# A change to a kernel

A Trainium2 kernel in raw Bass. Each change is traced through the code before it is run; then its result is given, and at the end why.

## The inputs

From the reference program:

~~~python
kernel_name = 'mk_decoder_postln_d1_seqx_r4_8e2ea2'
~~~

The reference program's inputs, by name, type and shape:

~~~text
x: float32 [32, 256, 256]
ctx_1024: float32 [32, 77, 256]
L0_attn_w_qkv: float32 [256, 768]
L0_attn_b_qkv: float32 [768]
L0_attn_w_proj: float32 [256, 256]
L0_attn_b_proj: float32 [256]
L0_xattn_w_q: float32 [256, 1024]
L0_xattn_w_k: float32 [256, 1024]
L0_xattn_w_v: float32 [256, 1024]
L0_xattn_w_o: float32 [1024, 256]
L0_ffn_k0: bool [512, 1024]
L0_ffn_k1: bool [1024, 1024]
L0_ffn_k2: bool [1024, 256]
L0_ffn_s0: float32 []
L0_ffn_s1: float32 []
L0_ffn_s2: float32 []
~~~

## The kernel

This version passes the check below. Parts that the changes do not touch are left out, as marked.

~~~python
from contextlib import ExitStack
import concourse.bass as bass
from concourse import mybir
F32 = mybir.dt.float32
F32R = mybir.dt.float32r
F16 = mybir.dt.float16
BF16 = mybir.dt.bfloat16
U8 = mybir.dt.uint8
ALU = mybir.AluOpType
ACT = mybir.ActivationFunctionType
AX_X = mybir.AxisListType.X
P = 128
# ... lines 13 to 15 left out
def nth(i, per, k):
    return i * per + k
def decoder_layer(nc, x, ctx, w_qkv, b_qkv, w_proj, b_proj, w_q, w_k, w_v, w_o, k0, k1, k2, s0, s1, s2, out):
    B, S, D = x.shape
    SK = ctx.shape[1]
    H = 16
    HD = D // H
    XD = w_q.shape[1] // H
    F = k1.shape[0]
    KD = D // P
    TB = S // P
    NP = H // 2
    KX = w_q.shape[1] // P
    KF = F // P
# ... lines 30 to 32 left out
    ROW_M = 3 * HD
    KST = ROW_M + 1
    NQ = D // HD // 2
    with ExitStack() as stack:
        def sb(name, shape, dt):
            return stack.enter_context(nc.sbuf_tensor(name, shape, dt))
        def sem(name):
            return stack.enter_context(nc.semaphore(name))
        wqkv_h = sb("wqkv_h", [P, KD, 3 * D], F32R)
        wqkv_l = sb("wqkv_l", [P, KD, 3 * D], F32R)
# ... lines 43 to 46 left out
        wk = sb("wk", [P, KD, H * XD], F32)
        wv = sb("wv", [P, KD, H * XD], F32)
        wo_h = sb("wo_h", [P, KX, D], F32R)
        wo_l = sb("wo_l", [P, KX, D], F32R)
        w0 = sb("w0", [P, KD, F], F16)
        w1 = sb("w1", [P, KF, F], F16)
# ... lines 53 to 56 left out
        ident = sb("ident", [P, P], F32)
# ... lines 58 to 65 left out
        x_in = sb("x_in", [P, TB, D], F32)
        xb = sb("xb", [P, TB, D], F32)
        xt_h = sb("xt_h", [P, KD, S], F32R)
        xt_l = sb("xt_l", [P, KD, S], F32R)
        low = sb("low", [P, KX, S], F32R)
        q2_l = low
        high = sb("high", [P, KX, S], F32R)
# ... lines 73 to 79 left out
        qk_h = probs_flat[:, 0:4 * S].bitcast(F32R).rearrange("p (m t) -> p m t", m=4)
        qk_l = probs_flat[:, 4 * S:8 * S].bitcast(F32R).rearrange("p (m t) -> p m t", m=4)
        o_h = sb("o_h", [P, KD, S], F32R)
        o_l = sb("o_l", [P, KD, S], F32R)
        x1 = sb("x1", [P, TB, D], F32)
        c_in = sb("c_in", [SK, D], F32)
        ct = sb("ct", [P, KD, SK + 1], F32)
# ... lines 87 to 90 left out
        o_raw = o2[:, 0:4, :]
# ... lines 92 to 94 left out
        x2 = sb("x2", [P, TB, D], F32)
        x2t_h = sb("x2t_h", [P, KD, S], F16)
        x2t_l = sb("x2t_l", [P, KD, S], F16)
        r0_h = sb("r0_h", [P, KF, S], F16)
        r0_l = sb("r0_l", [P, KF, S], F16)
        r1_h = sb("r1_h", [P, KF, S], F16)
        r1_l = sb("r1_l", [P, KF, S], F16)
# ... lines 102 to 107 left out
        neg_max = head_rows[0:H, :]
        neg_max2 = head_rows
        inv_h = head_rows
        stats = sb("stats", [P, 3, TB, 6], F32)
        mv = sb("mv", [P, 3, TB, 2], F32)
        var_eps = sb("var_eps", [P, 3, TB], F32)
        rstd = sb("rstd", [P, 3, TB], F32)
        ps = stack.enter_context(nc.psum_tensor("ps", [P, 8, 512], F32))
        w_in = [sem(f"w_in{n}") for n in range(4)]
        wkv_in = sem("wkv_in")
        kb_in = sem("kb_in")
        small_in = sem("small_in")
        x_loaded = sem("x_loaded")
        c_loaded = sem("c_loaded")
        q_stacked = sem("q_stacked")
        k_stacked = sem("k_stacked")
        max_stacked = sem("max_stacked")
        o_packed = sem("o_packed")
        stored = sem("stored")
        const_pool = sem("const_pool")
        const_dve = sem("const_dve")
        w_high = sem("w_high")
        w_low = sem("w_low")
        w_bin = sem("w_bin")
        coef = sem("coef")
        pe_xt, pe_qk, pe_v, pe_x2t, pe_ct, pe_k2, pe_v2 = (sem("pe_" + n) for n in "xt qk v x2t ct k2 v2".split())
        pe_sq, pe_mt, pe_st, pe_pv, pe_pj, pe_x1t = (sem("pe_" + n) for n in "sq mt st pv pj x1t".split())
        pe_q2, pe_sq2, pe_mt2, pe_st2, pe_pv2, pe_iv, pe_wo = (
            sem("pe_" + n) for n in "q2 sq2 mt2 st2 pv2 iv wo".split())
        pe_z0, pe_z1, pe_z2 = (sem("pe_" + n) for n in "z0 z1 z2".split())
        a_xt, a_qk, a_x2t, a_ct, a_k2, a_v2, a_nm, a_p, a_o, a_oh, a_x1t, a_q2, a_nm2, a_p2, a_o2, a_ih, a_o2h, a_r0, a_r1 = (
            sem("a_" + n) for n in "xt qk x2t ct k2 v2 nm p o oh x1t q2 nm2 p2 o2 ih o2h r0 r1".split())
        d_xt, d_qk, d_v, d_x2t, d_k2, d_v2, d_mx, d_rc, d_on, d_ol, d_y1, d_x1, d_x1t, d_q2, d_mx2, d_is, d_il = (
            sem("d_" + n) for n in "xt qk v x2t k2 v2 mx rc on ol y1 x1 x1t q2 mx2 is il".split())
        d_o2, d_o2l, d_y2, d_x2, d_r0, d_r1, d_y3, d_out = (
            sem("d_" + n) for n in "o2 o2l y2 x2 r0 r1 y3 out".split())
        d_bn = [sem(f"d_bn{n}") for n in range(3)]
        d_ag = [sem(f"d_ag{n}") for n in range(3)]
        g_xb, g_p = sem("g_xb"), sem("g_p")
        passed_dve, passed_pool = sem("passed_dve"), sem("passed_pool")
        g_ve = [sem(f"g_ve{n}") for n in range(3)]
        g_rs = [sem(f"g_rs{n}") for n in range(3)]
# ... lines 150 to 152 left out
        def column_pieces(n, stage, dst):
            if n:
                return [(stage, dst[:])]
            pieces = [(stage[:, :, 2 * D:], dst[:, :, 2 * D:])]
            for kk in range(KD):
                for m in range(2 * KD):
                    src = stage[:, kk, (m // 2) * D:(m // 2 + 1) * D].rearrange("p (n e d) -> p e d n", e=2, d=HD)
# ... lines 160 to 167 stand in the diff
        kb1 = probs[:].rearrange("p a b -> p (a b)").bitcast(U8).rearrange("p (k n) -> p k n", k=KF)
        o2_flat = o2[:].rearrange("p a b -> p (a b)")
        stage_qkv = o2_flat[:, 0:KD * 3 * D].rearrange("p (k n) -> p k n", k=KD)
        stage_p = o2_flat[:, KD * 3 * D:].rearrange("p (k n) -> p k n", k=KD)
        stage_q = o2_flat.rearrange("p (k n) -> p k n", k=KD)
        stage_o = probs_flat.rearrange("p (k n) -> p k n", k=KX)
        split = ((stage_qkv, wqkv_h, wqkv_l), (stage_p, wp_h, wp_l), (stage_q, wq_h, wq_l), (stage_o, wo_h, wo_l))
        @block.sync
        def _(sp):
            sp.dma_start(x_in[:], x[0].rearrange("(b p) d -> p b d", p=P)).then_inc(x_loaded, 16)
            sp.dma_start(c_in[:], ctx[0]).then_inc(c_loaded, 16)
            sp.dma_start(stage_qkv, w_qkv.rearrange("(k p) n -> p k n", p=P)).then_inc(w_in[0], 16)
            sp.dma_start(stage_p, w_proj.rearrange("(k p) n -> p k n", p=P)).then_inc(w_in[1], 16)
            for m in range(2 * KD):
                src = b_qkv[(m // 2) * D:(m // 2 + 1) * D].rearrange("(p e d) -> e d p", e=2, d=HD)[m % 2]
                sp.dma_start(bias_qk[:, m:m + 1], src, allow_slow_non_contiguous=True).then_inc(small_in, 16)
            for b in range(TB):
                sp.dma_start(bias_v[:, b, :], b_qkv[2 * D:3 * D].partition_broadcast(P)).then_inc(small_in, 16)
# ... lines 186 to 191 left out
            sp.dma_start(wk[:], w_k.rearrange("(k p) n -> p k n", p=P)).then_inc(wkv_in, 16)
# ... lines 193 to 198 left out
            def load(j):
                sp.wait_ge(pe_xt, nth(j, 1, 0))
                sp.wait_ge(g_xb, nth(j, 1, 0))
                sp.wait_ge(pe_ct, nth(j, 1, 0))
                sp.dma_start(x_in[:], x_rows[bass.ds(j * S, S), :].rearrange("(b p) d -> p b d", p=P))\
                  .then_inc(x_loaded, 16)
                sp.dma_start(c_in[:], ctx_rows[bass.ds(j * SK, SK), :]).then_inc(c_loaded, 16)
            def head_stacks(j):
                sp.wait_ge(a_qk, nth(j, 4, 4))
                sp.dma_start(qk_d[0], qk_h.bitcast(F32)).then_inc(qk_saved, 16)
                sp.wait_ge(d_qk, nth(j, 4, 4))
                sp.dma_start(qk_d[1], qk_l.bitcast(F32)).then_inc(qk_saved, 16)
                sp.wait_ge(qk_saved, nth(j, 32, 32))
                for dst, at, both, one, done in ((q_st, 0, HD, 0, q_stacked), (k_st, KD, 0, 2 * HD, k_stacked)):
                    for e in range(2):
                        src = qk_d[:, :, at + e, :].rearrange("a (d p) t -> (a d) p t", p=NP)
                        r = 64 * e + both
                        sp.dma_start(dst[r:r + 2 * HD, :, :].bitcast(F32), src).then_inc(done, 16)
                        r = 64 * e + one
                        sp.dma_start(dst[r:r + HD, :, :].bitcast(F32), src[0:HD]).then_inc(done, 16)
            def attention(i, first, f, more=True):
                if more:
                    load(i + 1)
                sp.wait_ge(a_nm, nth(i, 1, 1))
                sp.wait_ge(q_stacked, nth(i, 64, 64))
                for e in range(2):
                    sp.dma_start(q_st[64 * e + ROW_M:64 * e + ROW_M + 1, :, :].bitcast(F32),
# ... lines 226 to 236 stand in the diff
                    head_stacks(i + 1)
            def store(f):
                sp.wait_ge(d_out, nth(f, 2, 2))
# ... lines 240 to 243 left out
            with sp.Fori(1, B - 1) as i:
                attention(i, False, i - 1)
            attention(B - 1, False, B - 2, more=False)
            store(B - 1)
            sp.wait_ge(stored, 16 * B)
        @block.gpsimd
        def _(pool):
            pool.memset(ident[:], 0.0).then_inc(const_pool, 1)
# ... lines 252 to 260 left out
            pool.affine_select(out=head_row[:], in_=head_row[:], compare_op=ALU.is_equal, fill=0.0, base=0,
                               pattern=[[-1, 4], [-32, 4], [0, SK + 1]], channel_multiplier=1).then_inc(const_pool, 1)
# ... lines 263 to 270 left out
            def biased(j):
                pool.wait_ge(x_loaded, nth(j, 16, 16))
                pool.tensor_tensor(xb[:], x_in[:], bias_p[:], ALU.add).then_inc(g_xb, 1)
            def attention(i, first, f, more=True):
                for n in range(NP):
                    pool.wait_ge(a_p, nth(i, NP, n + 1))
# ... lines 277 to 286 left out
            def inverse_deviation(n, i):
                pool.wait_ge(d_ag[n], nth(i, 2, 2))
                pool.sem_inc(passed_pool, 1)
                pool.tensor_scalar(var_eps[:, n, :], mv[:, n, :, 1], EPS, None, ALU.add).then_inc(g_ve[n], 1)
# ... lines 291 to 294 left out
            with pool.Fori(1, B - 1) as i:
                attention(i, False, i - 1)
            attention(B - 1, False, B - 2, more=False)
            inverse_deviation(2, B - 1)
        @block.scalar
        def _(act):
            for n, (stage, high_part, _) in enumerate(split):
                act.wait_ge(w_in[n], 16)
                pieces = column_pieces(n, stage, high_part)
                for src, dst in pieces:
# ... lines 305 to 341 stand in the diff
                        act.wait_ge(pe_pv, nth(i, NP, n - 1))
                    b = 4 + 2 * (n % 2)
                    act.activation(pr[:, n % 2, :, :], ps[:, b:b + 2, P:512], ACT.Exp, scale=SELF_SCALE)\
                       .then_inc(a_p, 1)
                    if n in (5, NP - 1):
                        m = n // 6
                        act.wait_ge(pe_pv, nth(i, NP, 4 * m + 4))
                        act.activation(o_raw[:, 2 * m:2 * m + 2, :], ps[:, 2 + m, :], ACT.Copy).then_inc(a_o, 1)
# ... lines 350 to 356 stand in the diff
                act.activation(o_h[:, 1, :], o_c[:, 1, :], ACT.Copy).then_inc(a_oh, 1)
                act.wait_ge(pe_x1t, nth(i, 1, 1))
                act.activation(xt_h[:], ps[:, 6, :], ACT.Copy).then_inc(a_x1t, 1)
                for u in range(4):
                    act.wait_ge(pe_q2, nth(i, 4, u + 1))
                    act.activation(q2_h[:, 2 * u:2 * u + 2, :], ps[:, 6 + u % 2, :], ACT.Copy).then_inc(a_q2, 1)
                act.wait_ge(pe_mt2, nth(i, 1, 1))
                act.activation(neg_max2[:], ps[:, 2, 0:S], ACT.Copy, scale=-1.0).then_inc(a_nm2, 1)
                if more:
                    transposed_x(i + 1)
                for u in range(5):
                    if u < 4:
                        for e in range(2):
                            act.wait_ge(pe_st2, nth(i, 8, 2 * u + e + 1))
                            if u >= 2:
# ... lines 372 to 382 stand in the diff
                    queries_keys(i + 1, 1)
                for u in range(4):
                    act.wait_ge(d_o2, nth(i, 4, u + 1))
                    act.activation(high[:, 2 * u:2 * u + 2, :], o2[:, 2 * u:2 * u + 2, :], ACT.Copy)\
                       .then_inc(a_o2h, 1)
            def transposed_x2(f):
                act.wait_ge(pe_x2t, nth(f, 1, 1))
                act.activation(x2t_h[:], ps[:, 3, :], ACT.Copy).then_inc(a_x2t, 1)
            transposed_x(0)
            queries_keys(0, 0)
            queries_keys(0, 1)
            attention(0, True, None)
            with act.Fori(1, B - 1) as i:
                attention(i, False, i - 1)
# ... lines 397 to 405 stand in the diff
            dve.memset(v[:], 1.0).then_inc(const_dve, 1)
            dve.memset(kbd_h[:].bitcast(F32), 0.0).then_inc(const_dve, 1)
            dve.memset(row_max2[:], 0.0).then_inc(const_dve, 1)
# ... lines 409 to 431 left out
            dve.tensor_tensor(w0[:], kb0[:, 0:KD, :], kb0[:, KD:2 * KD, :], ALU.subtract).then_inc(w_bin, 1)
            dve.tensor_scalar(w1[:], kb1, ffn_coef[:, 1:2], ffn_coef[:, 2:3], ALU.mult, ALU.add).then_inc(w_bin, 1)
            dve.tensor_scalar(w2[:], kb2, 2.0, -1.0, ALU.mult, ALU.add).then_inc(w_bin, 1)
            dve.wait_ge(w_bin, 1)
            dve.tensor_scalar(w0[:], w0[:], ffn_coef[:, 0:1], None, ALU.mult).then_inc(w_bin, 1)
# ... lines 437 to 441 left out
            def layer_norm_stats(n, y, i):
                for b in range(TB):
                    dve.bn_stats(stats[:, n, b, :], y[:, b, :]).then_inc(d_bn[n], 1)
                for b in range(TB):
                    dve.wait_ge(d_bn[n], nth(i, 2, b + 1))
                    dve.sem_inc(passed_dve, 1)
                    dve.bn_aggr(mv[:, n, b, :], stats[:, n, b, :]).then_inc(d_ag[n], 1)
            def layer_norm_apply(n, dst, y, done, i):
                dve.wait_ge(g_rs[n], nth(i, 1, 1))
# ... lines 451 to 459 stand in the diff
                bank = 4 + h % 4
                for b, keys in enumerate((slice(0, P), slice(S, 2 * S))):
                    k = 2 * h + b
                    width = (b + 1) * P
                    if not (isinstance(i, int) and i == 0 and k < 4):
                        dve.wait_ge(d_mx, nth(i, 2 * H, k - 3))
                    dve.sem_inc(passed_dve, 1)
                    dve.tensor_tensor_reduce(out=junk[:, h % 2, b * P:b * P + width], in0=ps[:, bank, keys],
                                             in1=causal[:, b * P:b * P + width], scale=1.0, scalar=LOWEST,
                                             op0=ALU.add, op1=ALU.max, accum_out=row_max[:, b, h:h + 1])\
                       .then_inc(d_mx, 1)
            def transposed_x(j):
                dve.wait_ge(a_xt, nth(j, 1, 1))
                dve.tensor_tensor(xt_l[:].rearrange("p a b -> p (a b)"), ps[:, 3, :],
# ... lines 474 to 489 stand in the diff
            def self_output_low(i, m):
                dve.wait_ge(a_oh, nth(i, 2, m + 1))
                dve.tensor_tensor(o_l[:, m, :], o_c[:, m, :], o_h[:, m, :].bitcast(F32), ALU.subtract).then_inc(d_ol, 1)
            def attention(i, first, f, first_f=False, more=True):
                for n in range(2):
                    for e in range(2):
# ... lines 496 to 521 stand in the diff
                dve.tensor_copy(v2[:, 512:1024], ps[0:SK, 7, :]).then_inc(d_v2, 1)
                dve.wait_ge(pe_pj, nth(i, 1, 1))
                dve.tensor_tensor(x1[:].rearrange("p a b -> p (a b)"), ps[:, 4, :],
                                  xb[:].rearrange("p a b -> p (a b)"), ALU.add).then_inc(d_y1, 1)
                dve.wait_ge(d_y1, nth(i, 1, 1))
                layer_norm_stats(0, x1, i)
                layer_norm_apply(0, x1, x1, d_x1, i)
                dve.wait_ge(a_x1t, nth(i, 1, 1))
                dve.tensor_tensor(xt_l[:].rearrange("p a b -> p (a b)"), ps[:, 6, :],
                                  xt_h[:].rearrange("p a b -> p (a b)").bitcast(F32), ALU.subtract).then_inc(d_x1t, 1)
                for u in range(5):
                    if u < 4:
                        dve.wait_ge(a_q2, nth(i, 4, u + 1))
                        dve.tensor_tensor(q2_l[:, 2 * u:2 * u + 2, :].rearrange("p a b -> p (a b)"), ps[:, 6 + u % 2, :],
                                          q2_h[:, 2 * u:2 * u + 2, :].rearrange("p a b -> p (a b)").bitcast(F32),
                                          ALU.subtract).then_inc(d_q2, 1)
                    if u >= 1:
                        for t in (2 * u - 2, 2 * u - 1):
                            dve.wait_ge(pe_sq2, nth(i, KX, t + 1))
                            at = 64 * (t % 2) + t // 2
                            dve.tensor_reduce(row_max2[:, :, at:at + 33:32],
                                              ps[:, 4 + t % 2, :].rearrange("p (b e k) -> p b e k", b=2, e=2)[:, :, :, 0:SK],
                                              AX_X, ALU.max).then_inc(d_mx2, 1)
                if more:
                    transposed_x(i + 1)
                if not first:
                    ffn_sum(f, first_f)
# ... lines 549 to 553 left out
                if more:
                    queries_keys(i + 1, 0)
                    queries_keys(i + 1, 1)
                for u in range(5):
# ... lines 558 to 562 left out
                    if u < 2 and more:
                        queries_keys(i + 1, u + 2)
                    if u >= 1:
                        dve.wait_ge(a_o2h, nth(i, 4, u))
                        dve.tensor_tensor(low[:, 2 * u - 2:2 * u, :], o2[:, 2 * u - 2:2 * u, :],
                                          high[:, 2 * u - 2:2 * u, :].bitcast(F32), ALU.subtract).then_inc(d_o2l, 1)
# ... lines 569 to 575 stand in the diff
                layer_norm_apply(1, x2, x2, d_x2, i)
            def transposed_x2(f):
                dve.wait_ge(a_x2t, nth(f, 1, 1))
                dve.tensor_tensor(x2t_l[:].rearrange("p a b -> p (a b)"), ps[:, 3, :],
                                  x2t_h[:].rearrange("p a b -> p (a b)"), ALU.subtract).then_inc(d_x2t, 1)
            def ffn_sum(f, first_f):
                if not first_f:
                    dve.wait_ge(stored, nth(f, 16, 0))
                for b in range(TB):
                    dve.wait_ge(pe_z2, nth(f, 2, b + 1))
                    dve.scalar_tensor_tensor(y3[:, b, :], ps[:, b, 0:D], ffn_coef[:, 3:4], x2[:, b, :],
                                             ALU.mult, ALU.add).then_inc(d_y3, 1)
                dve.wait_ge(d_y3, nth(f, 2, 2))
# ... lines 589 to 592 left out
            for m in range(4):
                queries_keys(0, m)
            self_values(0)
            attention(0, True, None)
            attention(1, False, 0, first_f=True)
            with dve.Fori(2, B - 1) as i:
                attention(i, False, i - 1)
# ... lines 600 to 608 stand in the diff
        def _(pe):
            pe.wait_ge(const_pool, 14)
# ... lines 611 to 614 left out
            def transposes(src, bank, i, done):
                for kk in range(KD):
                    for b in range(TB):
# ... lines 618 to 626 stand in the diff
            def tokens_by_weights(dst, a_h, a_l, b, w_h, w_l, cols, blocks):
                rows = slice(b * P, (b + 1) * P)
                for kk in range(blocks):
                    for n, (a, w) in enumerate(((a_h, w_h), (a_l, w_h), (a_h, w_l))):
# ... lines 631 to 662 stand in the diff
                    pe.wait_ge(d_r1, nth(f, 4, 4))
                rows = slice(b * P, (b + 1) * P)
                for kk in range(KF):
                    pe.matmul(ps[:, b, 0:D], r1_h[:, kk, rows], w2[:, kk, :], start=kk == 0, stop=False)
                    last = pe.matmul(ps[:, b, 0:D], r1_l[:, kk, rows], w2[:, kk, :], start=False, stop=kk == KF - 1)
                last.then_inc(pe_z2, 1)
            def transposed_x2(f):
                pe.wait_ge(d_x2, nth(f, 2, 2))
                transposes(x2, 3, f, pe_x2t)
            def scores_by_query(i, h):
                if h >= 4:
                    pe.wait_ge(d_mx, nth(i, 2 * H, 2 * (h - 3)))
                rows = slice(64 * (h % 2), 64 * (h % 2) + ROW_M)
                for b in range(TB):
                    last = pe.matmul(ps[:, 4 + h % 4, b * S:(b + 1) * S], q_st[rows, h // 2, b * P:(b + 1) * P],
                                     k_st[rows, h // 2, :], start=True, stop=True)
                last.then_inc(pe_sq, 1)
            def scores_by_key(i, n):
                if n >= 2:
                    pe.wait_ge(a_p, nth(i, NP, n - 1))
                for e in range(2):
                    rows = slice(64 * e, 64 * e + KST)
# ... lines 685 to 688 left out
            def values(i, n):
                pe.wait_ge(g_p, nth(i, NP, n + 1))
                for e in range(2):
# ... lines 692 to 694 left out
                    rows = slice(32 * j, 32 * j + 32)
# ... lines 696 to 700 left out
            def cross_scores_by_query(i, t):
                if t >= 2:
                    pe.wait_ge(d_mx2, nth(i, KX, t - 1))
# ... lines 704 to 707 left out
            def cross_scores_by_key(i, u):
                if u >= 2:
                    pe.wait_ge(a_p2, nth(i, 8, 2 * u - 2))
                for e in range(2):
                    rows = slice(64 * e, 64 * e + 64)
                    for t in (2 * u, 2 * u + 1):
                        dst = ps[0:SK, 4 + 2 * (u % 2) + e, (t % 2) * S:(t % 2 + 1) * S]
# ... lines 715 to 720 left out
            def cross_values(i, u):
# ... lines 722 to 724 left out
                for t in (2 * u, 2 * u + 1):
                    for e in range(2):
                        p = probs[0:SK, 2 * (u % 2) + e, (t % 2) * S:(t % 2 + 1) * S]
                        pe.matmul(ps[64 * e:64 * e + 64, 2, (t % 2) * S:(t % 2 + 1) * S],
                                  v2[:, (2 * t + e) * XD:(2 * t + e + 1) * XD], p, start=True, stop=True)
                for t in (2 * u, 2 * u + 1):
                    for e in range(2):
                        p = probs[0:SK, 2 * (u % 2) + e, (t % 2) * S:(t % 2 + 1) * S]
                        j = (2 * t + e) % 4
# ... lines 734 to 750 stand in the diff
                if u >= 2:
                    pe.wait_ge(d_o2, nth(i, 4, u - 1))
                for t in (2 * u, 2 * u + 1):
                    dst = ps[:, 2 + u % 2, (t % 2) * S:(t % 2 + 1) * S]
                    seam = (2 * t + 1) * (SK + 1)
                    pair = head_row[:].rearrange("p u j k -> p (u j k)")[:, seam - XD:seam + XD]
# ... lines 757 to 804 stand in the diff
                                         start=kk == 0, stop=kk == KD - 1)
                    last.then_inc(pe_v2, 1)
                pe.wait_ge(a_oh, nth(i, 2, 2))
                pe.wait_ge(d_ol, nth(i, 2, 2))
                for b in range(TB):
                    last = tokens_by_weights(ps[:, 4, b * D:(b + 1) * D], o_h, o_l, b, wp_h, wp_l, slice(0, D), KD)
# ... lines 811 to 821 stand in the diff
                    if u < 4:
                        if u >= 2:
# ... lines 824 to 853 stand in the diff
                spread_inverse(i, 0)
                spread_inverse(i, 1)
                if more:
# ... lines 857 to 875 stand in the diff
            with pe.Fori(2, B - 1) as i:
                attention(i, False, i - 1)
# ... lines 878 to 886 stand in the diff
        "L0_xattn_w_k", "L0_xattn_w_v", "L0_xattn_w_o", "L0_ffn_k0", "L0_ffn_k1", "L0_ffn_k2", "L0_ffn_s0",
        "L0_ffn_s1", "L0_ffn_s2"]
def kernel(**inputs):
# ... lines 890 to 895 left out
    for name in _INS:
        a = _np.ascontiguousarray(inputs[name])
        arrays[f"in_{name}"] = a
        args.append(nc.dram_tensor(f"in_{name}", a.shape, _mybir.dt.from_np(a.dtype), kind="ExternalInput").ap())
    shape = tuple(inputs["x"].shape)
    args.append(nc.dram_tensor("out_0", shape, _mybir.dt.float32, kind="ExternalOutput").ap())
# ... lines 902 to 904 left out
~~~

## The check

Each version is built for the chip and then run in the instruction-level simulator with its race detector on. The run must end, and the outputs must be finite and agree with the reference within bounds. A version can fail by a data race, a semaphore race, a deadlock, NaN or inf, wrong values, a read of memory that it has not written, or a refusal by the build. The simulator fills memory that was never written with NaN and refuses most reads of bytes that still belong to an earlier tile.

## Change 1, to the kernel above

~~~diff
--- before.py
+++ after.py
@@ -160,8 +160,7 @@
                     pieces.append((src[:, m % 2], dst[:, kk, m * P:(m + 1) * P].rearrange("p (d n) -> p d n", n=NP)))
             return pieces
         qk_d = nc.dram_tensor("qk_scratch", [2, P, 2 * KD, S], F32, kind="Internal").ap()
-        o_d = nc.dram_tensor("o_scratch", [KD, 2, P, S], F32, kind="Internal").ap()
-        qk_saved, o_saved = sem("qk_saved"), sem("o_saved")
+        qk_saved = sem("qk_saved")
         block = stack.enter_context(nc.Block())
         kb0 = r0_h[:].rearrange("p a b -> p (a b)").bitcast(U8).rearrange("p (k n) -> p k n", k=2 * KD)
         kb2 = r0_l[:].rearrange("p a b -> p (a b)").bitcast(U8)[:, 0:KF * D].rearrange("p (k n) -> p k n", k=KF)
@@ -226,11 +225,10 @@
                                  neg_max[e::2, :].bitcast(F32)).then_inc(max_stacked, 16)
                 for m in range(KD):
                     sp.wait_ge(a_o, nth(i, 2, m + 1))
-                    sp.dma_start(o_d[m].rearrange("e p t -> p e t"), o_raw[:, 2 * m:2 * m + 2, :]).then_inc(o_saved, 16)
-                    sp.wait_ge(o_saved, nth(i, 32, 16 * m + 16))
-                    rows = o_d[m].rearrange("e (r two) t -> two (e r) t", two=2)
                     for part, dst in ((1, s_c), (0, o_c)):
-                        sp.dma_start(dst[:, m, :], rows[part]).then_inc(o_packed, 16)
+                        for e in range(2):
+                            sp.dma_start(dst[64 * e:64 * e + 64, m, :], o_raw[part::2, 2 * m + e, :])\
+                              .then_inc(o_packed, 16)
                 if not first:
                     store(f)
                 if more:
@@ -305,37 +303,37 @@
                     last = act.activation(dst, src, ACT.Copy)
                 last.then_inc(w_high, 1)
             act.wait_ge(small_in, 16 * 11)
-            def relu(z, r_h, pe_z, done, low_done, f, u):
+            def relu(bank, r_h, pe_z, done, f, u):
                 act.wait_ge(pe_z, nth(f, 4, u + 1))
-                act.activation(r_h[:, 2 * u:2 * u + 2, :], ps[:, u % 2, :], ACT.Relu).then_inc(done, 1)
+                act.activation(r_h[:, 2 * u:2 * u + 2, :], ps[:, bank, :], ACT.Relu).then_inc(done, 1)
             def transposed_x(j):
                 act.wait_ge(pe_xt, nth(j, 1, 1))
                 act.activation(xt_h[:], ps[:, 3, :], ACT.Copy).then_inc(a_xt, 1)
+                act.wait_ge(pe_ct, nth(j, 1, 1))
+                act.activation(ct[:, :, 0:SK], ps[:, 2, 2 * P:].rearrange("p (k t) -> p k t", k=2)[:, :, 0:SK],
+                               ACT.Copy).then_inc(a_ct, 1)
             def queries_keys(j, u):
                 act.wait_ge(pe_qk, nth(j, 2, u + 1))
                 for m in (2 * u, 2 * u + 1):
-                    act.activation(qk_h[:, m, :], ps[:, 6 + u, (m % 2) * S:(m % 2 + 1) * S], ACT.Identity,
+                    act.activation(qk_h[:, m, :], ps[:, 4 + u, (m % 2) * S:(m % 2 + 1) * S], ACT.Identity,
                                    bias=bias_qk[:, m:m + 1]).then_inc(a_qk, 1)
             def attention(i, first, f, more=True):
-                act.wait_ge(pe_ct, nth(i, 1, 1))
-                act.activation(ct[:, :, 0:SK], ps[:, 2, 0:2 * P].rearrange("p (k t) -> p k t", k=2)[:, :, 0:SK],
-                               ACT.Copy).then_inc(a_ct, 1)
                 for n in range(2):
                     act.wait_ge(pe_k2, nth(i, 2, n + 1))
-                    src = ps[:, 6 + n, :].rearrange("p (m t) -> p m t", m=4)
+                    src = ps[:, 4 + n, :].rearrange("p (m t) -> p m t", m=4)
                     for e in range(2):
                         act.activation(kbd_h[64 * e:64 * e + 64, 4 * n:4 * n + 4, e, 0:SK],
                                        src[64 * e:64 * e + 64, :, 0:SK], ACT.Copy).then_inc(a_k2, 1)
                 if not first:
                     transposed_x2(f)
                     for u in range(4):
-                        relu(ps, r0_h, pe_z0, a_r0, d_r0, f, u)
-                    relu(ps, r1_h, pe_z1, a_r1, d_r1, f, 0)
-                    relu(ps, r1_h, pe_z1, a_r1, d_r1, f, 1)
+                        relu(u, r0_h, pe_z0, a_r0, f, u)
+                    relu(0, r1_h, pe_z1, a_r1, f, 0)
+                    relu(1, r1_h, pe_z1, a_r1, f, 1)
                 act.wait_ge(pe_mt, nth(i, 1, 1))
                 act.activation(neg_max[:], ps[0:H, 2, 0:S], ACT.Copy, scale=-1.0).then_inc(a_nm, 1)
                 if not first:
-                    relu(ps, r1_h, pe_z1, a_r1, d_r1, f, 2)
+                    relu(0, r1_h, pe_z1, a_r1, f, 2)
                 for n in range(NP):
                     act.wait_ge(pe_st, nth(i, NP, n + 1))
                     if n >= 2:
@@ -350,7 +348,7 @@
                 act.wait_ge(d_on, nth(i, 2, 1))
                 act.activation(o_h[:, 0, :], o_c[:, 0, :], ACT.Copy).then_inc(a_oh, 1)
                 if not first:
-                    relu(ps, r1_h, pe_z1, a_r1, d_r1, f, 3)
+                    relu(1, r1_h, pe_z1, a_r1, f, 3)
                 act.wait_ge(pe_v2, nth(i, 2, 1))
                 act.activation(v2[:, 0:512], ps[0:SK, 5, :], ACT.Copy).then_inc(a_v2, 1)
                 act.wait_ge(d_on, nth(i, 2, 2))
@@ -372,11 +370,11 @@
                                 act.wait_ge(pe_pv2, nth(i, 4, u - 1))
                             act.activation(probs[0:SK, 2 * (u % 2) + e, :], ps[0:SK, 4 + 2 * (u % 2) + e, :],
                                            ACT.Exp, scale=CROSS_SCALE).then_inc(a_p2, 1)
+                    if u == 4 and more:
+                        queries_keys(i + 1, 0)
                     if u >= 1:
                         act.wait_ge(pe_pv2, nth(i, 4, u))
                         act.activation(o2[:, 2 * u - 2:2 * u, :], ps[:, 2, :], ACT.Copy).then_inc(a_o2, 1)
-                if more:
-                    queries_keys(i + 1, 0)
                 act.wait_ge(d_is, nth(i, 1, 1))
                 act.activation(inv_h[:], inv_s, ACT.Copy).then_inc(a_ih, 1)
                 if more:
@@ -397,9 +395,9 @@
             attention(B - 1, False, B - 2, more=False)
             transposed_x2(B - 1)
             for u in range(4):
-                relu(ps, r0_h, pe_z0, a_r0, d_r0, B - 1, u)
+                relu(u, r0_h, pe_z0, a_r0, B - 1, u)
             for u in range(4):
-                relu(ps, r1_h, pe_z1, a_r1, d_r1, B - 1, u)
+                relu(u % 2, r1_h, pe_z1, a_r1, B - 1, u)
         @block.vector
         def _(dve):
             dve.memset(k_st[:].bitcast(F32), 1.0).then_inc(const_dve, 1)
@@ -451,9 +449,9 @@
                 for b in range(TB):
                     dve.tensor_scalar(dst[:, b, :], y[:, b, :], mv[:, n, b, 0:1], rstd[:, n, b:b + 1],
                                       ALU.subtract, ALU.mult).then_inc(done, 1)
-            def relu_low(r_h, r_l, high_done, done, f, u):
+            def relu_low(bank, r_h, r_l, high_done, done, f, u):
                 dve.wait_ge(high_done, nth(f, 4, u + 1))
-                dve.scalar_tensor_tensor(r_l[:, 2 * u:2 * u + 2, :], ps[:, u % 2, :].rearrange("p (a t) -> p a t", a=2),
+                dve.scalar_tensor_tensor(r_l[:, 2 * u:2 * u + 2, :], ps[:, bank, :].rearrange("p (a t) -> p a t", a=2),
                                          0.0, r_h[:, 2 * u:2 * u + 2, :], ALU.max, ALU.subtract).then_inc(done, 1)
             def self_max(i, h):
                 dve.wait_ge(pe_sq, nth(i, H, h + 1))
@@ -474,16 +472,16 @@
                                   xt_h[:].rearrange("p a b -> p (a b)").bitcast(F32), ALU.subtract).then_inc(d_xt, 1)
             def queries_keys(j, m):
                 dve.wait_ge(a_qk, nth(j, 4, 2 * (m // 2) + 2))
-                dve.scalar_tensor_tensor(qk_l[:, m, :], ps[:, 6 + m // 2, (m % 2) * S:(m % 2 + 1) * S],
+                dve.scalar_tensor_tensor(qk_l[:, m, :], ps[:, 4 + m // 2, (m % 2) * S:(m % 2 + 1) * S],
                                          bias_qk[:, m:m + 1], qk_h[:, m, :].bitcast(F32),
                                          ALU.add, ALU.subtract).then_inc(d_qk, 1)
             def self_values(j):
                 dve.wait_ge(pe_v, nth(j, 1, 1))
                 dve.tensor_tensor(v[:, :, :, 0::2].rearrange("p b h d -> p (b h) d"),
-                                  ps[:, 5, :].rearrange("p (m d) -> p m d", d=HD),
+                                  ps[:, 6, :].rearrange("p (m d) -> p m d", d=HD),
                                   bias_v[:].rearrange("p b (h d) -> p (b h) d", d=HD), ALU.add).then_inc(d_v, 1)
             def self_output(i, m):
-                dve.wait_ge(o_packed, nth(i, 64, 32 * m + 32))
+                dve.wait_ge(o_packed, nth(i, 128, 64 * m + 64))
                 dve.reciprocal(s_c[:, m, :], s_c[:, m, :]).then_inc(d_rc, 1)
                 dve.wait_ge(d_rc, nth(i, 2, m + 1))
                 dve.tensor_tensor(o_c[:, m, :], o_c[:, m, :], s_c[:, m, :], ALU.mult).then_inc(d_on, 1)
@@ -496,26 +494,26 @@
                         dve.wait_ge(a_k2, nth(i, 4, 2 * n + e + 1))
                         rows = slice(64 * e, 64 * e + 64)
                         dve.tensor_tensor(k2_l[rows, 4 * n:4 * n + 4, 0:SK],
-                                          ps[:, 6 + n, :].rearrange("p (m t) -> p m t", m=4)[rows, :, 0:SK],
+                                          ps[:, 4 + n, :].rearrange("p (m t) -> p m t", m=4)[rows, :, 0:SK],
                                           kbd_h[rows, 4 * n:4 * n + 4, e, 0:SK].bitcast(F32), ALU.subtract)\
                            .then_inc(d_k2, 1)
                 if not first:
                     transposed_x2(f)
                     for u in range(4):
-                        relu_low(r0_h, r0_l, a_r0, d_r0, f, u)
+                        relu_low(u, r0_h, r0_l, a_r0, d_r0, f, u)
                 for h in range(10):
                     self_max(i, h)
                 if not first:
-                    relu_low(r1_h, r1_l, a_r1, d_r1, f, 0)
+                    relu_low(0, r1_h, r1_l, a_r1, d_r1, f, 0)
                 for h in range(10, H):
                     self_max(i, h)
                 if not first:
-                    relu_low(r1_h, r1_l, a_r1, d_r1, f, 1)
-                    relu_low(r1_h, r1_l, a_r1, d_r1, f, 2)
+                    relu_low(1, r1_h, r1_l, a_r1, d_r1, f, 1)
+                    relu_low(0, r1_h, r1_l, a_r1, d_r1, f, 2)
                 self_output(i, 0)
                 self_output_low(i, 0)
                 if not first:
-                    relu_low(r1_h, r1_l, a_r1, d_r1, f, 3)
+                    relu_low(1, r1_h, r1_l, a_r1, d_r1, f, 3)
                 self_output(i, 1)
                 self_output_low(i, 1)
                 dve.wait_ge(pe_v2, nth(i, 2, 2))
@@ -569,7 +567,7 @@
                 if more:
                     self_values(i + 1)
                 dve.wait_ge(pe_wo, nth(i, 1, 1))
-                dve.tensor_tensor(x2[:].rearrange("p a b -> p (a b)"), ps[:, 4, :],
+                dve.tensor_tensor(x2[:].rearrange("p a b -> p (a b)"), ps[:, 7, :],
                                   x1[:].rearrange("p a b -> p (a b)"), ALU.add).then_inc(d_y2, 1)
                 dve.wait_ge(d_y2, nth(i, 1, 1))
                 layer_norm_stats(1, x2, i)
@@ -600,9 +598,9 @@
             attention(B - 1, False, B - 2, more=False)
             transposed_x2(B - 1)
             for u in range(4):
-                relu_low(r0_h, r0_l, a_r0, d_r0, B - 1, u)
+                relu_low(u, r0_h, r0_l, a_r0, d_r0, B - 1, u)
             for u in range(4):
-                relu_low(r1_h, r1_l, a_r1, d_r1, B - 1, u)
+                relu_low(u % 2, r1_h, r1_l, a_r1, d_r1, B - 1, u)
             ffn_sum(B - 1, False)
             ffn_norm(B - 1)
         @block.tensor
@@ -618,9 +616,11 @@
                         last = pe.transpose(ps[:, bank, kk * S + b * P:kk * S + (b + 1) * P],
                                             src[:, b, kk * P:(kk + 1) * P], ident[:])
                 last.then_inc(done, 1)
-            def weights_by_tokens(dst, w_h, w_l, cols, a_h, a_l):
-                for kk in range(KD):
-                    for n, (w, a) in enumerate(((w_h, a_h), (w_h, a_l), (w_l, a_h))):
+            def weights_by_tokens(dst, w_h, w_l, cols, a_h, a_l, low_ready=None):
+                for n, (w, a) in enumerate(((w_h, a_h), (w_l, a_h), (w_h, a_l))):
+                    if n == 2 and low_ready:
+                        pe.wait_ge(*low_ready)
+                    for kk in range(KD):
                         last = pe.matmul(dst, w[:, kk, cols], a[:, kk, :], start=kk == 0 and n == 0,
                                          stop=kk == KD - 1 and n == 2)
                 return last
@@ -631,32 +631,31 @@
                         last = pe.matmul(dst, a[:, kk, rows], w[:, kk, cols], start=kk == 0 and n == 0,
                                          stop=kk == blocks - 1 and n == 2)
                 return last
-            def hidden(f, w, blocks, a_h, a_l, m):
-                for kk in range(blocks):
-                    pe.matmul(ps[:, (m // 2) % 2, (m % 2) * S:(m % 2 + 1) * S], w[:, kk, m * P:(m + 1) * P],
-                              a_h[:, kk, :], start=kk == 0, stop=False)
-                    last = pe.matmul(ps[:, (m // 2) % 2, (m % 2) * S:(m % 2 + 1) * S], w[:, kk, m * P:(m + 1) * P],
-                                     a_l[:, kk, :], start=False, stop=kk == blocks - 1)
-                return last
-            def layer0(f, u, first_f):
+            def layer0(f, u):
                 if u == 0:
                     pe.wait_ge(a_x2t, nth(f, 1, 1))
-                    pe.wait_ge(d_x2t, nth(f, 1, 1))
-                if u < 2:
-                    if not first_f:
-                        pe.wait_ge(d_y3, nth(f, 2, u - 1))
-                else:
-                    pe.wait_ge(d_r0, nth(f, 4, u - 1))
-                hidden(f, w0, KD, x2t_h, x2t_l, 2 * u)
-                hidden(f, w0, KD, x2t_h, x2t_l, 2 * u + 1).then_inc(pe_z0, 1)
-            def layer1(f, m):
+                for half, x2t in enumerate((x2t_h, x2t_l)):
+                    if u == 0 and half == 1:
+                        pe.wait_ge(d_x2t, nth(f, 1, 1))
+                    if u == 3 and half == 0:
+                        pe.wait_ge(d_x2t, nth(f, 1, 1))
+                    for m in (2 * u, 2 * u + 1):
+                        for kk in range(KD):
+                            last = pe.matmul(ps[:, u, (m % 2) * S:(m % 2 + 1) * S], w0[:, kk, m * P:(m + 1) * P],
+                                             x2t[:, kk, :], start=half == 0 and kk == 0, stop=half == 1 and kk == KD - 1)
+                last.then_inc(pe_z0, 1)
+            def layer1(f, q):
+                m, part = q // 4, q % 4
                 u = m // 2
-                if m == 0:
+                if q == 0:
                     pe.wait_ge(d_r0, nth(f, 4, 4))
-                if m % 2 == 0 and u >= 2:
+                if q % 8 == 0 and u >= 2:
                     pe.wait_ge(d_r1, nth(f, 4, u - 1))
-                last = hidden(f, w1, KF, r0_h, r0_l, m)
-                if m % 2:
+                for kk in (2 * part, 2 * part + 1):
+                    dst = ps[:, u % 2, (m % 2) * S:(m % 2 + 1) * S]
+                    pe.matmul(dst, w1[:, kk, m * P:(m + 1) * P], r0_h[:, kk, :], start=kk == 0, stop=False)
+                    last = pe.matmul(dst, w1[:, kk, m * P:(m + 1) * P], r0_l[:, kk, :], start=False, stop=kk == KF - 1)
+                if q % 8 == 7:
                     last.then_inc(pe_z1, 1)
             def layer2(f, b):
                 if b == 0:
@@ -734,17 +733,23 @@
                         last = pe.matmul(ps[32 * j:32 * j + 32, 3, 0:S], sum_col[:, u, :], p,
                                          start=u == 0, stop=u == 3)
                 last.then_inc(pe_pv2, 1)
-            def queries_keys(j):
-                pe.wait_ge(a_xt, nth(j, 1, 1))
-                pe.wait_ge(d_xt, nth(j, 1, 1))
-                for m in range(4):
-                    last = weights_by_tokens(ps[:, 6 + m // 2, (m % 2) * S:(m % 2 + 1) * S], wqkv_h, wqkv_l,
+            def transposed_inputs(j):
+                pe.wait_ge(x_loaded, nth(j, 16, 16))
+                transposes(x_in, 3, j, pe_xt)
+                pe.wait_ge(c_loaded, nth(j, 16, 16))
+                for kk in range(KD):
+                    last = pe.transpose(ps[:, 2, (2 + kk) * P:(2 + kk) * P + SK], c_in[:, kk * P:(kk + 1) * P],
+                                        ident[0:SK, 0:SK])
+                last.then_inc(pe_ct, 1)
+            def queries_keys(j, u):
+                for m in (2 * u, 2 * u + 1):
+                    last = weights_by_tokens(ps[:, 4 + m // 2, (m % 2) * S:(m % 2 + 1) * S], wqkv_h, wqkv_l,
                                              slice(m * P, (m + 1) * P), xt_h, xt_l)
                     if m % 2:
                         last.then_inc(pe_qk, 1)
             def self_values(j):
                 for b in range(TB):
-                    last = tokens_by_weights(ps[:, 5, b * D:(b + 1) * D], xt_h, xt_l, b, wqkv_h, wqkv_l,
+                    last = tokens_by_weights(ps[:, 6, b * D:(b + 1) * D], xt_h, xt_l, b, wqkv_h, wqkv_l,
                                              slice(2 * D, 3 * D), KD)
                 last.then_inc(pe_v, 1)
             def spread_inverse(i, u):
@@ -757,48 +762,46 @@
                     pe.matmul(dst, pair, inv_h[:], start=True, stop=False)
                     last = pe.matmul(dst, pair, inv_l[:], start=False, stop=True)
                 last.then_inc(pe_iv, 1)
+            LEAD = 0
             def attention(i, first, f, first_f=False, more=True):
-                pe.wait_ge(c_loaded, nth(i, 16, 16))
-                for kk in range(KD):
-                    last = pe.transpose(ps[:, 2, kk * P:kk * P + SK], c_in[:, kk * P:(kk + 1) * P], ident[0:SK, 0:SK])
-                last.then_inc(pe_ct, 1)
                 pe.wait_ge(a_ct, nth(i, 1, 1))
                 pe.wait_ge(d_qk, nth(i, 4, 4))
                 for m in range(KX):
                     for kk in range(KD):
-                        last = pe.matmul(ps[:, 6 + m // 4, (m % 4) * P:(m % 4) * P + SK], wk[:, kk, m * P:(m + 1) * P],
+                        last = pe.matmul(ps[:, 4 + m // 4, (m % 4) * P:(m % 4) * P + SK], wk[:, kk, m * P:(m + 1) * P],
                                          ct[:, kk, 0:SK], start=kk == 0, stop=kk == KD - 1)
                     if m % 4 == 3:
                         last.then_inc(pe_k2, 1)
                 if not first:
                     transposed_x2(f)
+                    if not first_f:
+                        pe.wait_ge(d_y3, nth(f, 2, 0))
                     for u in range(4):
-                        layer0(f, u, first_f)
+                        layer0(f, u)
                 pe.wait_ge(q_stacked, nth(i, 64, 64))
                 pe.wait_ge(k_stacked, nth(i, 64, 64))
+                pe.wait_ge(d_k2, nth(i, 4, 4))
                 pe.wait_ge(d_v, nth(i, 1, 1))
-                pe.wait_ge(d_k2, nth(i, 4, 4))
                 for h in range(H):
                     scores_by_query(i, h)
-                    if not first and h in (3, 6, 9, 12):
-                        layer1(f, h // 3 - 1)
+                    if not first and h >= LEAD:
+                        layer1(f, h - LEAD)
                 pe.wait_ge(d_mx, nth(i, 2 * H, 2 * H))
                 for b in range(TB):
                     last = pe.transpose(ps[0:H, 2, b * P:(b + 1) * P], row_max[:, b, :], ident[:])
                 last.then_inc(pe_mt, 1)
                 if not first:
-                    layer1(f, 4)
-                    layer1(f, 5)
+                    for q in range(H - LEAD, 24):
+                        layer1(f, q)
                 pe.wait_ge(max_stacked, nth(i, 32, 32))
                 pe.wait_ge(a_nm, nth(i, 1, 1))
                 for n in range(NP + 1):
                     if n < NP:
                         scores_by_key(i, n)
+                    if n < NP and not first:
+                        layer1(f, 24 + n)
                     if n >= 1:
                         values(i, n - 1)
-                if not first:
-                    layer1(f, 6)
-                    layer1(f, 7)
                 for n in range(2):
                     for kk in range(KD):
                         last = pe.matmul(ps[0:SK, 5 + 2 * n, :], ct[:, kk, 0:SK], wv[:, kk, n * 512:(n + 1) * 512],
@@ -811,11 +814,9 @@
                 last.then_inc(pe_pj, 1)
                 if not first:
                     layer2(f, 0)
-                    layer2(f, 1)
                 pe.wait_ge(d_x1, nth(i, 2, 2))
                 transposes(x1, 6, i, pe_x1t)
                 pe.wait_ge(a_x1t, nth(i, 1, 1))
-                pe.wait_ge(d_x1t, nth(i, 1, 1))
                 pe.wait_ge(a_v2, nth(i, 1, 1))
                 pe.wait_ge(d_v2, nth(i, 1, 1))
                 for u in range(5):
@@ -824,30 +825,35 @@
                             pe.wait_ge(d_q2, nth(i, 4, u - 1))
                         for t in (2 * u, 2 * u + 1):
                             last = weights_by_tokens(ps[:, 6 + u % 2, (t % 2) * S:(t % 2 + 1) * S], wq_h, wq_l,
-                                                     slice(t * P, (t + 1) * P), xt_h, xt_l)
+                                                     slice(t * P, (t + 1) * P), xt_h, xt_l,
+                                                     (d_x1t, nth(i, 1, 1)) if t == 0 else None)
                         last.then_inc(pe_q2, 1)
                     if u >= 1:
                         pe.wait_ge(a_q2, nth(i, 4, u))
                         cross_scores_by_query(i, 2 * u - 2)
                         cross_scores_by_query(i, 2 * u - 1)
+                if not first:
+                    layer2(f, 1)
                 pe.wait_ge(d_mx2, nth(i, KX, KX))
                 for b in range(TB):
                     last = pe.transpose(ps[:, 2, b * P:(b + 1) * P], row_max2[:, b, :], ident[:])
                 last.then_inc(pe_mt2, 1)
                 if more:
-                    pe.wait_ge(x_loaded, nth(i + 1, 16, 16))
-                    transposes(x_in, 3, i + 1, pe_xt)
+                    transposed_inputs(i + 1)
                 pe.wait_ge(a_nm2, nth(i, 1, 1))
                 pe.wait_ge(d_q2, nth(i, 4, 4))
                 for u in range(5):
                     if u < 4:
                         cross_scores_by_key(i, u)
                     if u == 1 and more:
+                        pe.wait_ge(a_ct, nth(i + 1, 1, 1))
                         pe.wait_ge(d_xt, nth(i + 1, 1, 1))
+                    if u == 4 and more:
+                        queries_keys(i + 1, 0)
                     if u >= 1:
                         cross_values(i, u - 1)
                 if more:
-                    queries_keys(i + 1)
+                    queries_keys(i + 1, 1)
                 pe.wait_ge(a_ih, nth(i, 1, 1))
                 pe.wait_ge(d_il, nth(i, 1, 1))
                 pe.wait_ge(a_o2, nth(i, 4, 4))
@@ -857,19 +863,21 @@
                     self_values(i + 1)
                 spread_inverse(i, 2)
                 spread_inverse(i, 3)
-                for b in range(TB):
-                    rows = slice(b * P, (b + 1) * P)
-                    for t in range(KX):
-                        if b == 0 and t % 2 == 0:
-                            pe.wait_ge(a_o2h, nth(i, 4, t // 2 + 1))
+                for t in range(KX):
+                    if t % 2 == 0:
+                        pe.wait_ge(a_o2h, nth(i, 4, t // 2 + 1))
+                    for n, (a, w) in enumerate(((high, wo_h), (high, wo_l), (low, wo_h))):
+                        if t % 2 == 0 and n == 2:
                             pe.wait_ge(d_o2l, nth(i, 4, t // 2 + 1))
-                        for n, (a, w) in enumerate(((high, wo_h), (low, wo_h), (high, wo_l))):
-                            last = pe.matmul(ps[:, 4, b * D:(b + 1) * D], a[:, t, rows], w[:, t, :],
+                        for b in range(TB):
+                            last = pe.matmul(ps[:, 7, b * D:(b + 1) * D], a[:, t, b * P:(b + 1) * P], w[:, t, :],
                                              start=t == 0 and n == 0, stop=t == KX - 1 and n == 2)
                 last.then_inc(pe_wo, 1)
-            pe.wait_ge(x_loaded, 16)
-            transposes(x_in, 3, 0, pe_xt)
-            queries_keys(0)
+            transposed_inputs(0)
+            pe.wait_ge(a_xt, 1)
+            pe.wait_ge(d_xt, 1)
+            queries_keys(0, 0)
+            queries_keys(0, 1)
             self_values(0)
             attention(0, True, None)
             attention(1, False, 0, first_f=True)
@@ -878,9 +886,9 @@
             attention(B - 1, False, B - 2, more=False)
             transposed_x2(B - 1)
             for u in range(4):
-                layer0(B - 1, u, False)
-            for m in range(KF):
-                layer1(B - 1, m)
+                layer0(B - 1, u)
+            for q in range(4 * KF):
+                layer1(B - 1, q)
             for b in range(TB):
                 layer2(B - 1, b)
 _INS = ["x", "ctx_1024", "L0_attn_w_qkv", "L0_attn_b_qkv", "L0_attn_w_proj", "L0_attn_b_proj", "L0_xattn_w_q",
~~~

### Trace

1. Hunks in order.
- `o_d`/`o_saved` removed; `o_packed` gets four direct DMAs per `m`.
- ScalarE: `relu` takes a bank; `ct` evacuation moves into `transposed_x`, reading bank 2 from column 256; q/k and k2 use banks 4 and 5; `queries_keys(i + 1, 0)` moves inside `u == 4`.
- VectorE: the matching bank edits, `self_values` reads bank 6, `x2` reads bank 7, `o_packed` counts are 128/64.
- TensorE: `weights_by_tokens` gets the order high·high, low-weight·high, high·low with a late `low_ready` wait; `layer0` uses bank u with halves outermost; `layer1` is split into quarters q; `transposed_inputs` is added; `layer2(f, 1)` moves; the standalone `d_x1t` wait is removed; output projection goes to bank 7 with `b` innermost; prologue and tail follow.

2. Packing DMAs. The old route took partition 2r+part of plane e to row 64e+r. The new source `o_raw[part::2, 2 * m + e, :]` with destination `dst[64 * e:64 * e + 64, m, :]` moves the same 64 rows. Four DMAs of 16 give 64 per m and 128 per i, matching `nth(i, 128, 64 * m + 64)`. The partition step is in dim 0. As before, m=1 copies are issued without waiting for m=0's to land, so this hazard's form is not new; it is a residual doubt, since issue order is not completion order.

3. `ct` at the loop edge. TensorE issues `pe_mt2` transposes into bank 2 columns 0:256, then `transposed_inputs(i + 1)`, whose context transposes write `ps[:, 2, (2 + kk) * P:...]`, columns 256 up. ScalarE reads `ps[:, 2, 0:S]` for `neg_max2`. Does TensorE wait for it? `pe.wait_ge(a_nm2, ...)` stands after `transposed_inputs`; inside are only `x_loaded` and `c_loaded`. The columns are disjoint, but it is one bank and the same quadrants. The Trainium skill's PSUM page says disjoint columns of one bank and quadrant still collide between two engines. This is an unordered bank conflict.

4. Deadlock around that edge? ScalarE runs nm2, `transposed_x(i + 1)` (needs `pe_xt`, `pe_ct`), then the exps. TensorE has issued both before it waits for `a_nm2`, then for `a_ct` and `d_xt` at u=1. VectorE reaches `transposed_x(i + 1)` after its cross maxima. `load(i + 1)` needs only `pe_ct >= i+1`, produced in the previous trip. No cycle shows.

5. `layer1` in quarters. h=0..15 issues q=0..15; `pe_z1` rises at q=7 and 15. VectorE runs maxima 0..9, then `relu_low` 0, which needs q=7, issued at h=7. q=16 waits `d_r1 >= 4f+1`, q=24 waits `4f+2`; VectorE reaches both without needing later TensorE work. q=23 precedes ScalarE's third relu, q=31 is at n=7. The chain advances, and banks 0 and 1 are reused only after their low reads.

6. `layer0`, bank u, columns 0:256 for m=2u and 256:512 for m=2u+1. Half 0: m=2u starts at kk=0, adds kk=1; then m=2u+1 starts in the same bank. Half 1 returns to m=2u with `start=False`. Does the first partial sum survive? The PSUM page of the Trainium skill says a starting matmul clears the written-bits of the whole 2 KiB bank on the quadrants written. So m=2u's half 1, kk=0 finds clear bits and overwrites: the whole high-part product is lost. On the chip that yields wrong values.

7. Output projection. At t=0, n=0, b=0 starts columns 0:256 of bank 7; b=1 starts columns 256:512 and clears b=0's bits; n=1, b=0 overwrites the first term. Again wrong values on the chip, already for i=0.

8. Moved q/k for the next trip. `queries_keys(i + 1, 0)` writes bank 4 before `cross_values(3)`. Bank 4 last held scores of u=2. ScalarE writes `qk_h` m=0,1 over probs slot 0; its u=3 wait `pe_pv2 >= 4i+3`, nth form with `u - 1` adjusted to the printed `nth(i, 4, u - 1)`, gives 4i+2 there.

9. Correcting step 8: the exp wait at u=3 gives 4i+2, but still at loop u=3 ScalarE runs `pe_pv2, nth(i, 4, u)` = 4i+3 for the o2 copy, before loop u=4. So `cross_values(2)` has finished with slots 0 and 1, and with its use of the u=2 scores. `qk_l` m=0,1 covers slot 2, which `cross_values(3)` reads; VectorE's order before its write lies in left-out lines 549 to 553, so this stays undecided.

10. The `d_x1t` wait. In attention(0): `transposes(x1, 6, i, pe_x1t)` fills all 512 columns of bank 6. ScalarE copies it (`a_x1t`). VectorE then waits `a_x1t` and runs `dve.tensor_tensor(xt_l..., ps[:, 6, :], xt_h..., ALU.subtract).then_inc(d_x1t, 1)`, reading all of bank 6. TensorE waits `a_x1t`, `a_v2`, `d_v2`, then u=0, t=0 calls `weights_by_tokens(ps[:, 6 + u % 2, ...])`, destination bank 6, columns 0:256.
Is there an order against VectorE's read? `low_ready` is waited only at n=2; passes n=0 and n=1, four matmuls, go first. The first has start set and overwrites bank 6. `d_v2` is incremented earlier in VectorE's program, before x1 is even formed, and `a_v2` precedes `a_x1t`. So only `a_x1t` gates, and it releases both engines at the same moment. The wait protected `xt_l` and also the PSUM source; the new place protects only `xt_l`. Overlapping bytes, a write against a read, nothing orders them.

11. Other reuse. `self_values` in bank 6 is covered by `d_v` before the scores; bank 7's x2 read by `d_x2` through `transposed_x2(f)`; `layer0(3)` by its `d_x2t` wait; k2 in 4 and 5 by `d_qk`. These close.

12. Ranking. The bank 6 race stands in attention(0), on every schedule, before any output is compared; the bank 2 conflict of step 3 follows in the same trip. The lost partial sums in steps 6 and 7 come later. No build refusal or cycle shows. The forecast is a data race, first on `ps[:, 6, :]` between VectorE's `d_x1t` subtract and TensorE's first query matmuls.

Verdict before the run: it fails with a data race (chance of passing: 2 in 100).

### Result

The version failed with a semaphore race.

~~~text
SemaphoreRace: SP (I-105) increments semaphore 112:o_packed from 64 to 80 and is not ordered after DVE (I-1025)'s wait for it >= 64, which can be met by SP (I-100) (incremented it to 16), SP (I-101) (incremented it to 32), SP (I-102) (incremented it to 48), SP (I-103) (incremented it to 64) and also by SP (I-101) (incremented it to 32), SP (I-102) (incremented it to 48), SP (I-103) (incremented it to 64) and this update: on hardware the wait may pass after either.
~~~

## Trying a fix

SP's I-100 to I-103 are the four packing copies of m=0 (16 to 64); I-105 belongs to m=1. DVE I-1025 is `self_output(0, 0)`'s wait for 64. SP holds m=1 only on `a_o`, so its completions may replace missing m=0 completions. Removing the `o_saved` wait between the groups exposed this. A repair can order m=1 after all four increments; waiting for 128*i+64 on SP does so and leaves the copies direct. Also mended: the bank 6 race of step 10 (bank 3 is free there), the bank 2 conflict of step 3 (`a_nm2` waited earlier), and the interleaved groups of steps 6 and 7 (each accumulation finishes before its bank neighbour starts). Other printed stacking waits ask for complete groups.

~~~diff
--- before.py
+++ after.py
@@ -226,4 +226,6 @@
                 for m in range(KD):
                     sp.wait_ge(a_o, nth(i, 2, m + 1))
+                    if m:
+                        sp.wait_ge(o_packed, nth(i, 128, 64 * m))
                     for part, dst in ((1, s_c), (0, o_c)):
                         for e in range(2):
@@ -355,5 +357,5 @@
                 act.activation(o_h[:, 1, :], o_c[:, 1, :], ACT.Copy).then_inc(a_oh, 1)
                 act.wait_ge(pe_x1t, nth(i, 1, 1))
-                act.activation(xt_h[:], ps[:, 6, :], ACT.Copy).then_inc(a_x1t, 1)
+                act.activation(xt_h[:], ps[:, 3, :], ACT.Copy).then_inc(a_x1t, 1)
                 for u in range(4):
                     act.wait_ge(pe_q2, nth(i, 4, u + 1))
@@ -526,5 +528,5 @@
                 layer_norm_apply(0, x1, x1, d_x1, i)
                 dve.wait_ge(a_x1t, nth(i, 1, 1))
-                dve.tensor_tensor(xt_l[:].rearrange("p a b -> p (a b)"), ps[:, 6, :],
+                dve.tensor_tensor(xt_l[:].rearrange("p a b -> p (a b)"), ps[:, 3, :],
                                   xt_h[:].rearrange("p a b -> p (a b)").bitcast(F32), ALU.subtract).then_inc(d_x1t, 1)
                 for u in range(5):
@@ -635,10 +637,10 @@
                 if u == 0:
                     pe.wait_ge(a_x2t, nth(f, 1, 1))
-                for half, x2t in enumerate((x2t_h, x2t_l)):
-                    if u == 0 and half == 1:
-                        pe.wait_ge(d_x2t, nth(f, 1, 1))
-                    if u == 3 and half == 0:
-                        pe.wait_ge(d_x2t, nth(f, 1, 1))
-                    for m in (2 * u, 2 * u + 1):
+                for m in (2 * u, 2 * u + 1):
+                    for half, x2t in enumerate((x2t_h, x2t_l)):
+                        if u == 0 and half == 1:
+                            pe.wait_ge(d_x2t, nth(f, 1, 1))
+                        if u == 3 and half == 0:
+                            pe.wait_ge(d_x2t, nth(f, 1, 1))
                         for kk in range(KD):
                             last = pe.matmul(ps[:, u, (m % 2) * S:(m % 2 + 1) * S], w0[:, kk, m * P:(m + 1) * P],
@@ -816,5 +818,5 @@
                     layer2(f, 0)
                 pe.wait_ge(d_x1, nth(i, 2, 2))
-                transposes(x1, 6, i, pe_x1t)
+                transposes(x1, 3, i, pe_x1t)
                 pe.wait_ge(a_x1t, nth(i, 1, 1))
                 pe.wait_ge(a_v2, nth(i, 1, 1))
@@ -839,7 +841,7 @@
                     last = pe.transpose(ps[:, 2, b * P:(b + 1) * P], row_max2[:, b, :], ident[:])
                 last.then_inc(pe_mt2, 1)
+                pe.wait_ge(a_nm2, nth(i, 1, 1))
                 if more:
                     transposed_inputs(i + 1)
-                pe.wait_ge(a_nm2, nth(i, 1, 1))
                 pe.wait_ge(d_q2, nth(i, 4, 4))
                 for u in range(5):
@@ -864,11 +866,11 @@
                 spread_inverse(i, 2)
                 spread_inverse(i, 3)
-                for t in range(KX):
-                    if t % 2 == 0:
-                        pe.wait_ge(a_o2h, nth(i, 4, t // 2 + 1))
-                    for n, (a, w) in enumerate(((high, wo_h), (high, wo_l), (low, wo_h))):
-                        if t % 2 == 0 and n == 2:
-                            pe.wait_ge(d_o2l, nth(i, 4, t // 2 + 1))
-                        for b in range(TB):
+                for b in range(TB):
+                    for t in range(KX):
+                        if b == 0 and t % 2 == 0:
+                            pe.wait_ge(a_o2h, nth(i, 4, t // 2 + 1))
+                        for n, (a, w) in enumerate(((high, wo_h), (high, wo_l), (low, wo_h))):
+                            if b == 0 and t % 2 == 0 and n == 2:
+                                pe.wait_ge(d_o2l, nth(i, 4, t // 2 + 1))
                             last = pe.matmul(ps[:, 7, b * D:(b + 1) * D], a[:, t, b * P:(b + 1) * P], w[:, t, :],
                                              start=t == 0 and n == 0, stop=t == KX - 1 and n == 2)
~~~

The new SP wait counts exactly m=0's four completions, so m=1 can no longer help meet VectorE's 64. Bank 3 is free once `a_oh` is reached and is reused only after `d_mx2`, and `a_nm2` depends on nothing issued later, so no cycle appears. Every accumulation now ends before its neighbour starts. The remaining risk is an ordering in left-out lines, such as VectorE's wait before it writes `qk_l`, or another fault that the early stop hid. Chance of passing: 77 in 100.

The patched version passed the check.

The run confirms that the combined patch passes in the simulator; it was not run on a chip. The added wait on `o_packed` cures the race by giving up the overlap of the `m = 1` copies with those of `m = 0`. The bank moves, the earlier `a_nm2` wait and the two loop orders were never tested alone. "Every accumulation now ends before its neighbour starts" is too wide: `cross_values` still interleaves sums in bank 3, in separate quadrants.

## Why change 1 failed

The Trainium skill's DMA page gives the rule: two DMAs in flight on one semaphore can fill each other's count, and issue order is not completion order. Before the change, the `o_d[m]` save and its `sp.wait_ge(o_saved, ...)` stood between the packing groups and likely protected the count through each engine's strongly ordered increments. On a chip `dve.reciprocal(s_c[:, m, :], ...)` or the multiply could read stale bytes.

The trace in hindsight. The verdict of failure was right, but the forecast named the wrong fault. Step 2 reached the right lines and noted that the `m = 1` copies start before those of `m = 0` land. It left this as a residual doubt and held that "As before" the hazard's "form is not new", which is false: the old `m = 1` copies first waited for `o_saved`. It never listed which increments could make 64, nor gave the deleted `sp.wait_ge(o_saved, nth(i, 32, 16 * m + 16))` a role.

Step 12 ranked the bank 6 race first without placing `self_output(i, 0)`, which VectorE executes before `layer_norm_apply(0, ...)` and the `d_x1t` subtract. Step 4 says that `load(i + 1)` needs only `pe_ct`, but the code also waits on `pe_xt` and `g_xb` there; this has no part in the fault.

The findings of steps 3, 6, 7 and 10 hold against the code, but no run reported them. The patched version has none of them. It waits for `a_nm2` before the context transposes, finishes each half-bank of `layer0` and of the output projection before the next starts, and moves the `x1` transposes to bank 3.

To carry over. When a change removes a wait or a DMA round trip between groups of copies that share one semaphore, list every set of increments that can meet the first wait. A matching total is not enough: each later increment must be ordered after the wait, or after the increments that the wait counts.
